# Prologue reschedule: start the first convolution before the last four weight blocks are transposed, with new PSUM banks, staging buffers and warm-up counts for those blocks

A Trainium2 kernel in raw Bass, reviewed for correctness before it was run.

## The reference

~~~python
import numpy as np
import jax
import jax.numpy as jnp
def _softmax(x, axis=-1):
    return jax.nn.softmax(x, axis=axis)
def _gelu(x):
    return jax.nn.gelu(x, approximate=True)
def _silu(x):
    return jax.nn.silu(x)
def _sigmoid(x):
    return jax.nn.sigmoid(x)
def _layernorm(x, axis=-1, eps=1e-05):
    m = jnp.mean(x, axis=axis, keepdims=True)
    v = jnp.var(x, axis=axis, keepdims=True)
    return (x - m) / jnp.sqrt(v + eps)
def _scatter_add(tgt, idx, src, axis=0):
    return tgt.at[idx].add(src)
def _segment_sum(src, seg, n):
    return jax.ops.segment_sum(src, seg, n)
kernel_name = 'mk_adaln_ffn_d1_seqx_r4_71960d'
def setup_inputs(seed: int=0):
    np.random.seed(seed)
    _w = jnp.asarray
    def _rec_inputs():
        import jax
        import jax.numpy as jnp
        _rk = jax.random.key(seed)
        x = -0.000125 + 0.9999 * jax.random.normal(jax.random.fold_in(_rk, 1), (64, 64, 1024), jnp.float32)
        _lenS = 64 - jax.random.randint(jax.random.fold_in(_rk, 7), (64,), 0, max(1, 64 // 4) + 1, jnp.int32)
        _lenS2 = 64 - jax.random.randint(jax.random.fold_in(_rk, 8), (64,), 0, max(1, 64 // 4) + 1, jnp.int32)
        cond_128 = 0.0061147 + 1.02565 * jax.random.normal(jax.random.fold_in(_rk, 11), (64, 128), jnp.float32)
        fside_S_0 = -0.022604 + 0.987366 * jax.random.normal(jax.random.fold_in(_rk, 12), (64,), jnp.float32)
        return (x, cond_128, fside_S_0)
    x, cond_128, fside_S_0 = _rec_inputs()
    def _L0_cond_setup():
        import jax, jax.numpy as jnp
        import numpy as np
        from jax import lax
        N, C_IN, L = (32, 64, 1024)
        C_OUT, K, GROUPS = (64, 9, 4)
        C_DIM, PAD, STRIDE = (128, 4, 1)
        key = jax.random.key(seed)
        k1, k2, k3, k4, k5 = jax.random.split(key, 5)
        x = jax.random.normal(k1, (N, C_IN, L), dtype=jnp.float32)
        c = jax.random.normal(k2, (N, C_DIM), dtype=jnp.float32)
        weight = jax.random.normal(k3, (C_OUT, C_IN // GROUPS, K), dtype=jnp.float32)
        c_weight = jax.random.normal(k4, (C_OUT, C_DIM), dtype=jnp.float32)
        bias = jax.random.normal(k5, (C_OUT,), dtype=jnp.float32)
        return {'x': x, 'c': c, 'weight': weight, 'c_weight': c_weight, 'bias': bias}
    _L0_cond_all = _L0_cond_setup()
    _L0_cond_in = {k: v for k, v in _L0_cond_all.items() if k in ('weight', 'c_weight')}
    del _L0_cond_all
    def _L0_ffn_setup():
        import jax, jax.numpy as jnp
        import numpy as np
        C_CLAMP = 0.5
        EPS = 1e-06
        key = jax.random.key(seed)
        ks = jax.random.split(key, 6)
        B_, S, D, O, R, E = (4, 512, 1024, 1024, 16, 8)
        x = jax.random.normal(ks[0], (B_, S, D), dtype=jnp.float32)
        W = jax.random.normal(ks[1], (O, D), dtype=jnp.float32) * (1.0 / np.sqrt(D))
        b = jax.random.normal(ks[2], (O,), dtype=jnp.float32) * 0.01
        A = jax.random.normal(ks[3], (E, D, R), dtype=jnp.float32) * (1.0 / np.sqrt(D))
        Bm = jax.random.normal(ks[4], (E, R, O), dtype=jnp.float32) * (1.0 / np.sqrt(R))
        p_scores = jax.random.uniform(ks[5], (E,), dtype=jnp.float32)
        return {'x': x, 'W': W, 'b': b, 'A': A, 'B': Bm, 'p_scores': p_scores}
    _L0_ffn_all = _L0_ffn_setup()
    _L0_ffn_in = {k: v for k, v in _L0_ffn_all.items() if k in ('W', 'b', 'A', 'B', 'p_scores')}
    del _L0_ffn_all
    return {'x': x, 'cond_128': cond_128, 'fside_S_0': fside_S_0, 'L0_cond_weight': _L0_cond_in['weight'], 'L0_cond_c_weight': _L0_cond_in['c_weight'], 'L0_ffn_W': _L0_ffn_in['W'], 'L0_ffn_b': _L0_ffn_in['b'], 'L0_ffn_A': _L0_ffn_in['A'], 'L0_ffn_B': _L0_ffn_in['B'], 'L0_ffn_p_scores': _L0_ffn_in['p_scores']}
def reference(x, cond_128, fside_S_0, L0_cond_weight, L0_cond_c_weight, L0_ffn_W, L0_ffn_b, L0_ffn_A, L0_ffn_B, L0_ffn_p_scores):
    import jax
    import jax.numpy as jnp
    def _L0_cond_ref(x, c, weight, c_weight, bias):
        import jax, jax.numpy as jnp
        import numpy as np
        from jax import lax
        N, C_IN, L = (32, 64, 1024)
        C_OUT, K, GROUPS = (64, 9, 4)
        C_DIM, PAD, STRIDE = (128, 4, 1)
        out = lax.conv_general_dilated(x, weight, window_strides=(STRIDE,), padding=[(PAD, PAD)], dimension_numbers=('NCH', 'OIH', 'NCH'), feature_group_count=GROUPS)
        ctx = jnp.einsum('nd,od->no', c, c_weight)
        out = out + ctx[:, :, None] + bias[None, :, None]
        return out
    def _L0_ffn_ref(x, W, b, A, B, p_scores):
        import jax, jax.numpy as jnp
        import numpy as np
        C_CLAMP = 0.5
        EPS = 1e-06
        z = jnp.einsum('bsd,od->bso', x, W) + b
        u = jnp.einsum('bsd,edr->ebsr', x, A)
        m = jnp.einsum('ebsr,ero,e->bso', u, B, p_scores)
        norm_z = jnp.linalg.norm(z, axis=-1, keepdims=True)
        norm_m = jnp.linalg.norm(m, axis=-1, keepdims=True)
        gamma = jnp.minimum(C_CLAMP * norm_z / (norm_m + EPS), 1.0)
        return z + gamma * m
    x = x + _L0_ffn_ref(_L0_cond_ref(x, cond_128, L0_cond_weight, L0_cond_c_weight, fside_S_0), L0_ffn_W, L0_ffn_b, L0_ffn_A, L0_ffn_B, L0_ffn_p_scores)
    return x
_drawn_inputs = setup_inputs
def setup_inputs(seed=0):
    import zlib
    import numpy as np
    out = dict(_drawn_inputs(seed))
    spreads = {}
    factors = {'L0_ffn_b': 64.0}
    for name, (base, spread) in spreads.items():
        noise = np.random.default_rng([zlib.crc32(name.encode()), seed]).standard_normal(out[name].shape)
        drawn = base * np.exp(spread * noise) if base else spread * noise
        out[name] = jnp.asarray(drawn.astype(out[name].dtype))
    for name, factor in factors.items():
        out[name] = (out[name] * factor).astype(out[name].dtype)
    return out
~~~

## The kernel before

This version passed the check below.

~~~python
from contextlib import ExitStack
import concourse.bass as bass
from concourse import mybir
F32 = mybir.dt.float32
F32R = mybir.dt.float32r
BF16 = mybir.dt.bfloat16
ALU = mybir.AluOpType
ACT = mybir.ActivationFunctionType
AX_X = mybir.AxisListType.X
P = 128
BANK = 512
C_CLAMP = 0.5
EPS = 1e-6
def build(nc, x, cond, bias, conv_w, cond_w, ffn_w, ffn_b, ffn_a, ffn_bm, p_scores, out):
    N, C, L = x.shape
    CO, CI, K = conv_w.shape
    G = C // CI
    OG = CO // G
    PAD = K // 2
    S = P // CI
    J = L // S
    D = cond.shape[1]
    O = ffn_w.shape[0]
    E, _, R = ffn_a.shape
    ER = E * R
    NB = 4
    W2 = NB * C // P
    NT = NB // W2
    STEPS = N // NB
    XP = L + PAD
    JE = J + 2
    OB = O // P
    H = O // BANK
    SLOTS = 2 * S + S - 1
    Q0 = S // 4
    JB = J // 32
    KT = JB * Q0
    assert KT == S and J == P and OG * S == P and ER == P and S == 2 * PAD and H == 2 and G == NB == 4
    x_tiles = x.rearrange("(t w n) c l -> (t w) (n c) l", w=W2, n=NT)
    out_tiles = out.rearrange("(t w n) c l -> (t w) (n c) l", w=W2, n=NT)
    with ExitStack() as ctx:
        def sb(name, shape, dt=F32):
            return ctx.enter_context(nc.sbuf_tensor(name, shape, dt))
        def sem(name):
            return ctx.enter_context(nc.semaphore(name))
        wt_hi, wt_lo = (sb(f"wt_{h}", [P, S, O], F32R) for h in ("hi", "lo"))
        a_hi, a_lo = (sb(f"a_{h}", [P, S, ER], F32R) for h in ("hi", "lo"))
        pb_hi, pb_lo = (sb(f"pb_{h}", [P, O], F32R) for h in ("hi", "lo"))
        toep_hi, toep_lo = (sb(f"toep_{h}", [P, G, 2, P], F32R) for h in ("hi", "lo"))
        row_add = sb("row_add", [P, G, N])
        b_rows = sb("b_rows", [P, O])
        x_in = sb("x_in", [P, W2, XP])
        x_keep = sb("x_keep", [P, 2, W2, L])
        xq = sb("xq", [P, W2 * L])
        xe = sb("xe", [P, W2 * L])
        xs_hi, xs_lo = (sb(f"xs_{h}", [P, NB, G, JE], F32R) for h in ("hi", "lo"))
        y = sb("y", [P, 2, NB, J])
        yt = sb("yt", [P, 2, NB, J])
        yT_hi, yT_lo = (sb(f"yT_{h}", [P, 2, KT, W2 * P], F32R) for h in ("hi", "lo"))
        u_hi, u_lo = (sb(f"u_{h}", [P, W2 * P], F32R) for h in ("hi", "lo"))
        zb = sb("zb", [P, W2, O])
        squares = sb("squares", [P, O // 2])
        ident = sb("ident", [P, P])
        half = sb("half", [P, 2])
        ssq = sb("ssq", [P, W2, 2])
        norms = sb("norms", [P, W2, 2])
        den = sb("den", [P, W2])
        rden = sb("rden", [P, W2])
        gamma = sb("gamma", [P, W2])
        conv_nat = xe[0:CO, 0:CI * K]
        w_pad = sb("w_pad", [CO, SLOTS, CI])
        cond_nat = xe[0:N, CI * K:CI * K + D]
        cond_w_nat = xe[0:CO, CI * K + D:CI * K + 2 * D]
        w_spare = sb("w_spare", [P, BANK])
        condT = sb("condT", [D, N + CO])
        bias_nat = sb("bias_nat", [1, CO])
        p_nat = sb("p_nat", [1, E])
        p_wide = sb("p_wide", [1, ER])
        ones = sb("ones", [1, N])
        p_col = sb("p_col", [P, 1])
        wide = yt[:, :, :, :].rearrange("p b n j -> p b (n j)").rearrange("p b (g q o) -> p b g q o", g=G, q=S)
        cw_wide, bias_wide = wide[:, 0, :, :, :], wide[0:1, 1, :, :, :]
        a_nat = y[:, :, :, :].rearrange("p c n j -> p (c n j)").rearrange("p (e q r) -> p e q r", e=E, q=S)
        b_nat = zb[:, 1, :]
        w_slots = [zb[:, 0, :], zb[:, 1, :], x_keep[:, 0, 0, :], x_keep[:, 0, 1, :],
                   x_keep[:, 1, 0, :], x_keep[:, 1, 1, :], b_rows[:, :]]
        w_sorted = [v.rearrange("p (k x) -> p k x", k=KT // 2)
                    for v in (w_spare[:, :], squares[:, :], yt[:, 0, :, :].rearrange("p n j -> p (n j)"),
                              yt[:, 1, :, :].rearrange("p n j -> p (n j)"))]
        z_ps = ctx.enter_context(nc.psum_tensor("z_ps", [P, H, BANK], F32))
        m_ps = ctx.enter_context(nc.psum_tensor("m_ps", [P, H, BANK], F32))
        conv_ps = [ctx.enter_context(nc.psum_tensor(f"conv_ps{i}", [P, BANK], F32)) for i in range(3)]
        side = ctx.enter_context(nc.psum_tensor("side", [P, BANK], F32))
        toep_ps, a_ps = conv_ps[0:2], [conv_ps[2], side]
        w_banks = [z_ps[:, 0, :], z_ps[:, 1, :], m_ps[:, 0, :], m_ps[:, 1, :]]
        small_loaded, b_rows_loaded = sem("small_loaded"), sem("b_rows_loaded")
        a_loaded, b_loaded = sem("a_loaded"), sem("b_loaded")
        w_loaded = [sem(f"w_loaded{i}") for i in range(OB)]
        ident_zero, ident_ready, w_pad_zero, w_pad_ready = (
            sem(s) for s in ("ident_zero", "ident_ready", "w_pad_zero", "w_pad_ready"))
        consts_set = sem("consts_set")
        cond_turned, cond_copied, widened, toep_placed, rows_summed, rows_copied = (
            sem(s) for s in ("cond_turned", "cond_copied", "widened", "toep_placed", "rows_summed", "rows_copied"))
        toep_hi_ready, toep_ready = sem("toep_hi_ready"), sem("toep_ready")
        pool_sorted, act_sorted = sem("pool_sorted"), sem("act_sorted")
        w_turned, w_hi_ready, w_ready, w_late_ready = (
            sem(s) for s in ("w_turned", "w_hi_ready", "w_ready", "w_late_ready"))
        a_permuted, a_hi_ready, a_ready, pb_scaled, pb_hi_ready, pb_ready = (
            sem(s) for s in ("a_permuted", "a_hi_ready", "a_ready", "pb_scaled", "pb_hi_ready", "pb_ready"))
        conv_done, u_done, z_done, m_done = sem("conv_done"), sem("u_done"), sem("z_done"), sem("m_done")
        x_edge_hi, x_hi_ready, y_hi_ready, u_hi_ready, squared = (
            sem(s) for s in ("x_edge_hi", "x_hi_ready", "y_hi_ready", "u_hi_ready", "squared"))
        x_ended, x_turned, x_back, x_edge_lo, x_cleared = (
            sem(s) for s in ("x_ended", "x_turned", "x_back", "x_edge_lo", "x_cleared"))
        x_kept, x_lo_ready, conv_biased, y_turned, y_lo_ready, u_lo_ready = (
            sem(s) for s in ("x_kept", "x_lo_ready", "conv_biased", "y_turned", "y_lo_ready", "u_lo_ready"))
        z_biased, gamma_steps, out_ready = sem("z_biased"), sem("gamma_steps"), sem("out_ready")
        z_free, m_free = sem("z_free"), sem("m_free")
        x_added, norms_ready = sem("x_added"), sem("norms_ready")
        exchanged = sem("exchanged")
        x_loaded = [sem(f"x_loaded{w}") for w in range(W2)]
        stored = [[sem(f"stored{s}{w}") for w in range(W2)] for s in range(2)]
        block = ctx.enter_context(nc.Block())
        def steps(engine, step):
            with engine.Fori(0, STEPS // 2 - 1) as pair:
                step(pair * 2 + 1, 1, pair + 1)
                step(pair * 2 + 2, 0, pair + 1)
            step(STEPS - 1, 1, STEPS // 2)
        def is_last(t):
            return isinstance(t, int) and t == STEPS - 1
        def lower(v):
            return v[0:P // 2]
        def x_half(g0):
            return xq[:, :].rearrange("p (a jb g0 jf) -> p a g0 jb jf", jb=JB, g0=2, jf=32)[:, :, g0, :, :]
        x_column0 = lower(xq[:, :].rearrange("p (a jb g0 jf) -> p a g0 jb jf", jb=JB, g0=2, jf=32)[:, :, :, 0, 0])
        def xs_parts(v, g0):
            return v[:, :, :, 0:J].rearrange("p n (gp g0) (jb jf) -> p (n gp) g0 jb jf", g0=2, jf=32)[:, :, g0, :, :]
        def xs_last(v):
            return lower(v[:, :, :, J].rearrange("p n (gp g0) -> p (n gp) g0", g0=2))
        def toep_part(c, q0):
            hi, lo = (v[:, :, c, :].rearrange("p g (qq q0 o) -> p g qq q0 o", qq=4, q0=Q0)[:, :, :, q0, :]
                      for v in (toep_hi, toep_lo))
            nat = toep_ps[c][:, :].rearrange("p (q0 qq g o) -> p q0 g qq o", q0=Q0, qq=4, g=G)
            return hi, lo, nat[:, q0, :, :, :]
        POOL_SORTS, ACT_SORTS = (1, 3, 5, 7, 9, 11, 13), (0, 2, 4, 6, 8, 10, 12, 14, 15)
        def sorted_by(k):
            for sorts, signal in ((POOL_SORTS, pool_sorted), (ACT_SORTS, act_sorted)):
                if k in sorts:
                    return signal, sorts.index(k) + 1
        W_LATE = 2 * OB - 4
        def w_bank(k):
            return w_banks[k % 4 if k < W_LATE else 2 + k % 2]
        def bank_left(k):
            return (w_ready if k < W_LATE else w_hi_ready), k + 1
        def w_whole(k):
            w, a = divmod(k - W_LATE, 2)
            return x_keep[:, 1, w, a * BANK:(a + 1) * BANK].rearrange("p (q o) -> p q o", q=4)
        def w_part(v, k):
            ob, h = divmod(k, 2)
            return v[:, 4 * h:4 * h + 4, ob * P:(ob + 1) * P]
        def sort_w(engine, copy, k):
            ob, h = divmod(k, 2)
            engine.wait_ge(w_loaded[ob], 16)
            if k in (2, 3):
                engine.wait_ge(rows_summed, 1)
            if k >= len(w_sorted):
                engine.wait_ge(w_turned, k - len(w_sorted) + 1)
            for a in range(2):
                jb = 2 * h + a
                part = w_slots[ob % len(w_slots)][:, jb * 32 * S:(jb + 1) * 32 * S].rearrange("p (jf q) -> p q jf", q=S)
                dst = w_sorted[k % len(w_sorted)][:, a * Q0:(a + 1) * Q0, :].rearrange(
                    "p k (qq jf) -> p (k qq) jf", qq=4)
                last = copy(dst, part)
            last.then_inc(sorted_by(k)[0], 1)
        def add_x(engine, f, par, w):
            engine.wait_ge(z_biased, 4 * f + 2 * w + 2)
            engine.tensor_tensor(x_keep[:, par, w, :], x_keep[:, par, w, :], zb[:, w, :],
                                 ALU.add).then_inc(x_added, 1)
        @block.sync
        def _(sp):
            def load_x(tile, w):
                sp.dma_start(x_in[:, w, PAD:XP],
                             x_tiles[bass.ds(tile, 1), :, :].rearrange("a p l -> (a p) l")
                             ).then_inc(x_loaded[w], 16)
            def snapped(value):
                return value if isinstance(value, int) else sp.snap(value)
            def load_w(ob):
                sp.dma_start(w_slots[ob % len(w_slots)], ffn_w[ob * P:(ob + 1) * P, :]).then_inc(w_loaded[ob], 16)
            for w in range(W2):
                sp.sem_inc(stored[1][w], 16)
            for w in range(W2):
                load_x(w, w)
            sp.dma_start(conv_nat, conv_w.rearrange("o i k -> o (i k)")).then_inc(small_loaded, 16)
            sp.dma_start(cond_nat, cond).then_inc(small_loaded, 16)
            sp.dma_start(cond_w_nat, cond_w).then_inc(small_loaded, 16)
            sp.dma_start(bias_nat[:, :], bias.rearrange("(a o) -> a o", a=1)).then_inc(small_loaded, 16)
            sp.dma_start(p_nat[:, :], p_scores.rearrange("(a e) -> a e", a=1)).then_inc(small_loaded, 16)
            for ob in range(len(w_slots)):
                load_w(ob)
                if ob == OB // 2 - 1:
                    sp.dma_start(a_nat, ffn_a.rearrange("e (j q) r -> j e q r", q=S)).then_inc(a_loaded, 16)
            def load_next(t, w):
                tile, turned, kept = (snapped(v) for v in (W2 * t + W2 + w, 4 * t + 2 * w + 2, W2 * t + w + 1))
                sp.wait_ge(x_turned, turned)
                sp.wait_ge(x_kept, kept)
                load_x(tile, w)
            def exchange(t):
                first = isinstance(t, int) and t == 0
                turned, free = (snapped(v) for v in (4 * t + 4, t))
                sp.wait_ge(x_turned, turned)
                if not first:
                    sp.wait_ge(x_back, free)
                for a in range(4):
                    for b in range(4):
                        src = xq[32 * a:32 * a + 32, :].rearrange("p (w b x) -> p w b x", w=W2, b=4)
                        dst = xe[32 * b:32 * b + 32, :].rearrange("p (w a x) -> p w a x", w=W2, a=4)
                        sp.dma_start(dst[:, :, a, :], src[:, :, b, :]).then_inc(exchanged, 16)
            sp.wait_ge(cond_turned, 1)
            sp.wait_ge(w_pad_ready, 1)
            exchange(0)
            sp.wait_ge(w_turned, 2)
            load_w(OB - 1)
            for w in range(W2):
                load_next(0, w)
            sp.wait_ge(w_turned, 4)
            sp.dma_start(b_nat, ffn_bm.rearrange("e r o -> (e r) o")).then_inc(b_loaded, 16)
            sp.wait_ge(w_turned, 14)
            sp.dma_start(b_rows[:, :], ffn_b.rearrange("(a o) -> a o", a=1).partition_broadcast(P)
                         ).then_inc(b_rows_loaded, 16)
            def store(f, par, w):
                tile, whole = (snapped(v) for v in (W2 * f + w, W2 * f + w + 1))
                sp.wait_ge(out_ready, whole)
                sp.dma_start(out_tiles[bass.ds(tile, 1), :, :].rearrange("a p l -> (a p) l"),
                             x_keep[:, par, w, :]).then_inc(stored[par][w], 16)
            exchange(1)
            with sp.Fori(0, STEPS // 2 - 1) as pair:
                for par in (1, 0):
                    t = pair * 2 + (2 - par)
                    for w in range(W2):
                        load_next(t, w)
                    exchange(t + 1)
                    for w in range(W2):
                        store(t - 1, 1 - par, w)
            for w in range(W2):
                store(STEPS - 2, 0, w)
            for w in range(W2):
                store(STEPS - 1, 1, w)
            for w in range(W2):
                sp.wait_ge(stored[0][w], 16 * (STEPS // 2))
                sp.wait_ge(stored[1][w], 16 * (STEPS // 2) + 16)
        WARM0, WARM1, WARM2, WARM3 = 26, 16, 8, 20
        @block.tensor
        def _(pe):
            def three(ps, pairs, first=True, last=True):
                for i, (lh, ll, rh, rl) in enumerate(pairs):
                    for k, (a, b) in enumerate(((lh, rh), (lh, rl), (ll, rh))):
                        mm = pe.matmul(ps, a, b, start=(first and i == 0 and k == 0),
                                       stop=(last and i == len(pairs) - 1 and k == 2))
                return mm
            def conv(t, g):
                first = isinstance(t, int) and t == 0
                if g == 0:
                    pe.wait_ge(x_lo_ready, W2 * t + W2)
                if g == 3:
                    pe.wait_ge(conv_biased, 4 * t + 1)
                elif not first:
                    pe.wait_ge(conv_biased, 4 * t - 4 + (4, 2, 3)[g])
                three(conv_ps[g % 3][:, :].rearrange("p (n j) -> p n j", n=NB),
                      [(toep_hi[:, g, c, :], toep_lo[:, g, c, :],
                        xs_hi[:, :, g, c:c + J], xs_lo[:, :, g, c:c + J]) for c in range(2)]
                      ).then_inc(conv_done, 1)
            def u(f, par):
                pe.wait_ge(y_lo_ready, 4 * f + 4)
                three(side[:, 0:W2 * P],
                      [(a_hi[:, q, :], a_lo[:, q, :], yT_hi[:, par, q, :], yT_lo[:, par, q, :])
                       for q in range(KT)]).then_inc(u_done, 1)
            def z(f, par, w, h, part):
                if part == 0:
                    if h == H - 1:
                        pe.wait_ge(w_late_ready, 4)
                    pe.wait_ge(z_free, 4 * f + 2 * w + h + 1)
                rows, cols = slice(w * P, (w + 1) * P), slice(h * BANK, (h + 1) * BANK)
                mm = three(z_ps[:, h, :],
                           [(yT_hi[:, par, q, rows], yT_lo[:, par, q, rows],
                             wt_hi[:, q, cols], wt_lo[:, q, cols]) for q in (2 * part, 2 * part + 1)],
                           first=(part == 0), last=(part == 3))
                if part == 3:
                    mm.then_inc(z_done, 1)
            def m(f, w):
                if w == 0:
                    pe.wait_ge(pb_ready, 1)
                    pe.wait_ge(u_lo_ready, f + 1)
                pe.wait_ge(m_free, W2 * f + w + 1)
                rows = slice(w * P, (w + 1) * P)
                for h in range(H):
                    cols = slice(h * BANK, (h + 1) * BANK)
                    mm = three(m_ps[:, h, :],
                               [(u_hi[:, rows], u_lo[:, rows], pb_hi[:, cols], pb_lo[:, cols])])
                mm.then_inc(m_done, 1)
            def keep_warm(count):
                for _ in range(count):
                    pe.transpose(w_banks[0][:, 0:P], ident[:, :], ident[:, :])
            pe.wait_ge(ident_ready, 1)
            keep_warm(WARM0)
            pe.wait_ge(small_loaded, 16 * 5)
            pe.transpose(side[:, 0:N], cond_nat, ident[0:N, 0:N])
            pe.transpose(side[:, N:N + CO], cond_w_nat, ident[0:CO, 0:CO]).then_inc(cond_turned, 1)
            keep_warm(WARM1)
            pe.wait_ge(cond_copied, 1)
            pe.wait_ge(widened, 3)
            pe.wait_ge(consts_set, 1)
            for g in range(G):
                pe.matmul(side[:, N * g:N * (g + 1)], cw_wide[:, g, :, :].rearrange("d q o -> d (q o)"),
                          condT[:, 0:N], start=True, stop=False)
                pe.matmul(side[:, N * g:N * (g + 1)],
                          bias_wide[:, g, :, :].rearrange("d q o -> d (q o)"), ones[:, :],
                          start=False, stop=True)
            pe.matmul(a_ps[0][:, 0:2], p_wide[:, :], ones[:, 0:2], start=True, stop=True).then_inc(rows_summed, 1)
            def place_toep(c):
                pe.wait_ge(w_pad_ready, 1)
                for q in range(S):
                    first = S * c + S - 1 - q
                    mm = pe.matmul(toep_ps[c][:, q * CO:(q + 1) * CO],
                                   w_pad[:, first:first + S, :].rearrange("o k i -> o (k i)"),
                                   ident[0:CO, 0:CO], start=True, stop=True)
                mm.then_inc(toep_placed, 1)
            def permute_a(part):
                for jb in (2 * part, 2 * part + 1):
                    for q0 in range(Q0):
                        kt = jb * Q0 + q0
                        cols = slice(kt % 4 * ER, (kt % 4 + 1) * ER)
                        for qq in range(4):
                            mm = pe.matmul(a_ps[part][32 * qq:32 * qq + 32, cols], ident[:, 32 * jb:32 * jb + 32],
                                           a_nat[:, :, 4 * q0 + qq, :], start=True, stop=True)
                mm.then_inc(a_permuted, 1)
            def turn_w(k):
                pe.wait_ge(*sorted_by(k))
                if k >= 4:
                    pe.wait_ge(*bank_left(k - 4 if k < W_LATE else k - 2))
                for a in range(4):
                    tr = pe.transpose(w_bank(k)[:, a * P:(a + 1) * P], w_sorted[k % len(w_sorted)][:, a, :],
                                      ident[:, :])
                tr.then_inc(w_turned, 1)
            for k in range(8):
                turn_w(k)
                if k in (1, 3):
                    place_toep(k // 2)
            pe.wait_ge(a_loaded, 16)
            pe.wait_ge(rows_copied, 1)
            for part in range(2):
                permute_a(part)
            for k in range(8, 2 * OB):
                turn_w(k)
            keep_warm(WARM2)
            pe.wait_ge(toep_ready, 2)
            pe.wait_ge(a_ready, 2)
            for g in range(G):
                conv(0, g)
            keep_warm(WARM3)
            pe.wait_ge(w_ready, W_LATE)
            def step(t, par, turn):
                f, fp = t - 1, 1 - par
                u(f, fp)
                for part in range(4):
                    z(f, fp, 0, 0, part)
                for part in range(3):
                    z(f, fp, 0, 1, part)
                conv(t, 0)
                z(f, fp, 0, 1, 3)
                m(f, 0)
                conv(t, 1)
                z(f, fp, 1, 0, 0)
                conv(t, 2)
                z(f, fp, 1, 0, 1)
                conv(t, 3)
                for part in range(2, 4):
                    z(f, fp, 1, 0, part)
                for part in range(4):
                    z(f, fp, 1, 1, part)
                m(f, 1)
            steps(pe, step)
            u(STEPS - 1, 1)
            for w in range(W2):
                for h in range(H):
                    if (w, h) == (W2 - 1, H - 1):
                        m(STEPS - 1, w)
                    for part in range(4):
                        z(STEPS - 1, 1, w, h, part)
                if w < W2 - 1:
                    m(STEPS - 1, w)
        @block.scalar
        def _(act):
            def copy(dst, src):
                return act.activation(dst, src, ACT.Copy)
            def x_edge_high(t):
                act.wait_ge(x_back, t + 1)
                if not (isinstance(t, int) and t == 0):
                    act.wait_ge(conv_done, 4 * t)
                copy(xs_last(xs_hi), x_column0).then_inc(x_edge_hi, 1)
            def x_high(t, g0):
                act.wait_ge(x_cleared, t + 1)
                copy(xs_parts(xs_hi, g0), x_half(g0)).then_inc(x_hi_ready, 1)
            def y_high(t, par, g):
                act.wait_ge(y_turned, 4 * t + g + 1)
                yv = yT_hi[:, par, :, :].rearrange("p k (n g o) -> p g n k o", n=NB, g=G)
                copy(yv[:, g, :, :, :],
                     yt[:, g % 2, :, :].rearrange("p n (k o) -> p n k o", k=KT)).then_inc(y_hi_ready, 1)
            def u_high(f):
                act.wait_ge(u_done, f + 1)
                copy(u_hi[:, :], side[:, 0:W2 * P]).then_inc(u_hi_ready, 1)
            def square_z(f, w, after_m=False):
                if after_m:
                    act.wait_ge(squared, 4 * f + 2 * w + 1)
                act.wait_ge(z_biased, 4 * f + 2 * w + 2)
                act.activation(squares[:, :].bitcast(BF16), zb[:, w, :], ACT.Square,
                               accum_out=ssq[:, w, 0:1]).then_inc(squared, 1)
            def square_m(f, w, after_z=True):
                act.wait_ge(squared, 4 * f + 2 * w + after_z)
                act.wait_ge(m_done, W2 * f + w + 1)
                act.activation(squares[:, :].bitcast(BF16), m_ps[:, :, :].rearrange("p h c -> p (h c)"), ACT.Square,
                               accum_out=ssq[:, w, 1:2]).then_inc(squared, 1)
            def w_high(k):
                act.wait_ge(w_turned, k + 1)
                if k >= W_LATE:
                    copy(w_whole(k), w_bank(k).rearrange("p (q o) -> p q o", q=4))
                copy(w_part(wt_hi, k), w_bank(k).rearrange("p (q o) -> p q o", q=4)).then_inc(w_hi_ready, 1)
            def sort(k):
                sort_w(act, copy, k)
            def a_high(part):
                act.wait_ge(a_permuted, part + 1)
                copy(a_hi[:, 4 * part:4 * part + 4, :],
                     a_ps[part][:, :].rearrange("p (k x) -> p k x", x=ER)).then_inc(a_hi_ready, 1)
            def bias_conv(g):
                act.wait_ge(conv_done, g + 1)
                if g >= 2:
                    act.wait_ge(y_turned, g - 1)
                for n in range(NB):
                    last = act.activation(y[:, g % 2, n, :], conv_ps[g % 3][:, n * J:(n + 1) * J], ACT.Identity,
                                          bias=row_add[:, g, n:n + 1])
                last.then_inc(conv_biased, 1)
            def toep_high(c):
                act.wait_ge(toep_placed, c + 1)
                for q0 in range(Q0):
                    hi, _, nat = toep_part(c, q0)
                    last = copy(hi, nat)
                last.then_inc(toep_hi_ready, 1)
            act.wait_ge(cond_turned, 1)
            copy(condT[:, :], side[0:D, 0:N + CO]).then_inc(cond_copied, 1)
            act.wait_ge(cond_copied, 1)
            copy(cw_wide[:, :, :, :],
                 condT[:, N:N + CO].rearrange("d (g o) -> d g o", g=G).unsqueeze(2)
                 .to_broadcast([D, G, S, OG])).then_inc(widened, 1)
            act.wait_ge(small_loaded, 16 * 5)
            copy(bias_wide[:, :, :, :],
                 bias_nat[:, :].rearrange("a (g o) -> a g o", g=G).unsqueeze(2)
                 .to_broadcast([1, G, S, OG])).then_inc(widened, 1)
            copy(p_wide[:, :].rearrange("a (e r) -> a e r", e=E),
                 p_nat[:, :].unsqueeze(2).to_broadcast([1, E, R])).then_inc(widened, 1)
            act.wait_ge(w_pad_zero, 1)
            copy(w_pad[:, S - 1:S - 1 + K, :],
                 conv_nat.rearrange("o (i k) -> o k i", k=K)).then_inc(w_pad_ready, 1)
            sort(0)
            act.wait_ge(rows_summed, 1)
            copy(row_add[:, :, :], side[:, 0:G * N].rearrange("p (g n) -> p g n", g=G))
            copy(p_col[:, :], a_ps[0][:, 0:1]).then_inc(rows_copied, 1)
            for ob in range(4):
                sort(2 * ob + 2)
                w_high(2 * ob)
                w_high(2 * ob + 1)
                if ob < 2:
                    toep_high(ob)
            for w in range(W2):
                act.wait_ge(x_loaded[w], 16)
                copy(x_keep[:, 0, w, :], x_in[:, w, PAD:XP]).then_inc(x_kept, 1)
            for part in range(2):
                a_high(part)
            sort(10)
            x_edge_high(0)
            w_high(8)
            x_high(0, 0)
            w_high(9)
            sort(12)
            x_high(0, 1)
            w_high(10)
            w_high(11)
            sort(14)
            w_high(12)
            w_high(13)
            sort(15)
            bias_conv(0)
            bias_conv(1)
            y_high(0, 0, 0)
            bias_conv(2)
            y_high(0, 0, 1)
            w_high(14)
            bias_conv(3)
            y_high(0, 0, 2)
            y_high(0, 0, 3)
            w_high(15)
            act.wait_ge(b_loaded, 16)
            act.activation(b_nat, b_nat, ACT.Copy, scale=p_col[:, :]).then_inc(pb_scaled, 1)
            act.wait_ge(pb_scaled, 1)
            copy(pb_hi[:, :], b_nat).then_inc(pb_hi_ready, 1)
            x_edge_high(1)
            for g0 in range(2):
                x_high(1, g0)
            def step(t, par, turn):
                f = t - 1
                u_high(f)
                square_z(f, 0)
                y_high(t, par, 0)
                square_m(f, 0)
                for g in range(1, G):
                    y_high(t, par, g)
                square_z(f, 1)
                square_m(f, 1)
                if not is_last(t):
                    x_edge_high(t + 1)
                    for g0 in range(2):
                        x_high(t + 1, g0)
            steps(act, step)
            u_high(STEPS - 1)
            square_z(STEPS - 1, 0)
            square_m(STEPS - 1, 0)
            square_m(STEPS - 1, 1, after_z=False)
            square_z(STEPS - 1, 1, after_m=True)
        @block.vector
        def _(dve):
            def rest(dst, whole, high):
                return dve.tensor_tensor(dst, whole, high.bitcast(F32), ALU.subtract)
            def keep_x(t, par, w, stores):
                dve.wait_ge(x_loaded[w], 16 * t + 16)
                dve.wait_ge(stored[par][w], 16 * stores)
                dve.tensor_copy(x_keep[:, par, w, :], x_in[:, w, PAD:XP]).then_inc(x_kept, 1)
            def turn_x(t):
                first = isinstance(t, int) and t == 0
                for w in range(W2):
                    dve.wait_ge(x_loaded[w], 16 * t + 16)
                dve.tensor_copy(x_in[:, :, 0:PAD], x_in[:, :, L:XP]).then_inc(x_ended, 1)
                dve.wait_ge(x_ended, t + 1)
                if not first:
                    dve.wait_ge(x_lo_ready, 2 * t)
                for w in range(W2):
                    rows = x_in[:, w, 0:L].rearrange("p (jb jf sp s0) -> p s0 sp jb jf", jf=32, sp=4, s0=2)
                    turned = xq[:, w * L:(w + 1) * L].rearrange("p (b g0 s0 i) -> p s0 b g0 i", g0=2, s0=2, i=CI)
                    for s0 in range(2):
                        dve.transpose(turned[:, s0, :, :, :], rows[:, s0, :, :, :]).then_inc(x_turned, 1)
            def turn_back(t):
                dve.wait_ge(exchanged, 256 * t + 256)
                dve.transpose(xq[:, :], xe[:, :]).then_inc(x_back, 1)
            def x_edge_low(t):
                dve.wait_ge(x_edge_hi, t + 1)
                rest(xs_last(xs_lo), x_column0, xs_last(xs_hi)).then_inc(x_edge_lo, 1)
                dve.wait_ge(x_edge_lo, t + 1)
                dve.memset(x_column0, 0.0).then_inc(x_cleared, 1)
            def x_low(t, g0):
                dve.wait_ge(x_hi_ready, 2 * t + g0 + 1)
                rest(xs_parts(xs_lo, g0), x_half(g0), xs_parts(xs_hi, g0)).then_inc(x_lo_ready, 1)
            def conv_bias(t, g):
                dve.wait_ge(conv_done, 4 * t + g + 1)
                dve.wait_ge(y_turned, 4 * t + g - 1)
                dve.tensor_tensor(y[:, g % 2, :, :],
                                  conv_ps[g % 3][:, :].rearrange("p (n j) -> p n j", n=NB),
                                  row_add[:, g, bass.ds(t * NB, NB)].unsqueeze(2).to_broadcast([P, NB, J]),
                                  ALU.add).then_inc(conv_biased, 1)
            def turn_y(t, g):
                first = isinstance(t, int) and t == 0
                dve.wait_ge(conv_biased, 4 * t + g + 1)
                if not first or g >= 2:
                    dve.wait_ge(y_lo_ready, 4 * t + g - 1)
                dve.transpose(yt[:, g % 2, :, :].rearrange("p n j -> p (n j)"),
                              y[:, g % 2, :, :].rearrange("p n j -> p (n j)")).then_inc(y_turned, 1)
            def y_low(t, par, g):
                dve.wait_ge(y_hi_ready, 4 * t + g + 1)
                lo, hi = (v[:, par, :, :].rearrange("p k (n g o) -> p g n k o", n=NB, g=G)[:, g, :, :, :]
                          for v in (yT_lo, yT_hi))
                rest(lo, yt[:, g % 2, :, :].rearrange("p n (k o) -> p n k o", k=KT), hi).then_inc(y_lo_ready, 1)
            def biased_turned(t, g):
                conv_bias(t, g)
                turn_y(t, g)
            def u_low(f):
                dve.wait_ge(u_hi_ready, f + 1)
                rest(u_lo[:, :], side[:, 0:W2 * P], u_hi[:, :]).then_inc(u_lo_ready, 1)
            def z_bias(f, w, h):
                dve.wait_ge(z_done, 4 * f + 2 * w + h + 1)
                cols = slice(h * BANK, (h + 1) * BANK)
                dve.tensor_tensor(zb[:, w, cols], z_ps[:, h, :], b_rows[:, cols],
                                  ALU.add).then_inc(z_biased, 1)
                dve.wait_ge(z_biased, 4 * f + 2 * w + h + 1)
                dve.sem_inc(z_free, 1)
            def finish(f, par, w):
                tile = W2 * f + w
                dve.wait_ge(norms_ready, tile + 1)
                dve.tensor_scalar(den[:, w:w + 1], norms[:, w, 1:2], EPS, 1 / C_CLAMP,
                                  ALU.add, ALU.mult).then_inc(gamma_steps, 1)
                dve.wait_ge(gamma_steps, 3 * tile + 1)
                dve.reciprocal(rden[:, w:w + 1], den[:, w:w + 1]).then_inc(gamma_steps, 1)
                dve.wait_ge(gamma_steps, 3 * tile + 2)
                dve.tensor_scalar(gamma[:, w:w + 1], norms[:, w, 0:1], rden[:, w:w + 1], 1.0,
                                  ALU.mult, ALU.min).then_inc(gamma_steps, 1)
                dve.wait_ge(gamma_steps, 3 * tile + 3)
                dve.wait_ge(x_added, tile + 1)
                dve.scalar_tensor_tensor(x_keep[:, par, w, :], m_ps[:, :, :].rearrange("p h c -> p (h c)"),
                                         gamma[:, w:w + 1], x_keep[:, par, w, :],
                                         ALU.mult, ALU.add).then_inc(out_ready, 1)
                dve.wait_ge(out_ready, tile + 1)
                dve.sem_inc(m_free, 1)
            dve.sem_inc(z_free, 2)
            dve.sem_inc(m_free, 1)
            dve.memset(xs_hi[P // 2:P, :, :, J].bitcast(F32), 0.0)
            dve.memset(xs_lo[P // 2:P, :, :, J].bitcast(F32), 0.0)
            dve.memset(half[:, :], 0.5)
            dve.memset(ones[:, :], 1.0).then_inc(consts_set, 1)
            turn_x(0)
            def w_low(k):
                dve.wait_ge(w_hi_ready, k + 1)
                rest(w_part(wt_lo, k), w_bank(k).rearrange("p (q o) -> p q o", q=4),
                     w_part(wt_hi, k)).then_inc(w_ready, 1)
            def a_low(part):
                dve.wait_ge(a_hi_ready, part + 1)
                cols = (slice(None), slice(4 * part, 4 * part + 4))
                rest(a_lo[cols], a_ps[part][:, :].rearrange("p (k x) -> p k x", x=ER), a_hi[cols]
                     ).then_inc(a_ready, 1)
            def toep_low(c):
                dve.wait_ge(toep_hi_ready, c + 1)
                for q0 in range(Q0):
                    hi, lo, nat = toep_part(c, q0)
                    last = rest(lo, nat, hi)
                last.then_inc(toep_ready, 1)
            for k in range(8):
                w_low(k)
                if k in (1, 3):
                    toep_low(k // 2)
            turn_back(0)
            for part in range(2):
                a_low(part)
            x_edge_low(0)
            w_low(8)
            x_low(0, 0)
            w_low(9)
            x_low(0, 1)
            w_low(10)
            w_low(11)
            turn_x(1)
            turn_y(0, 0)
            for g in range(1, G):
                turn_y(0, g)
                y_low(0, 0, g - 1)
            y_low(0, 0, G - 1)
            dve.wait_ge(pb_hi_ready, 1)
            rest(pb_lo[:, :], b_nat, pb_hi[:, :]).then_inc(pb_ready, 1)
            dve.wait_ge(b_rows_loaded, 16)
            dve.wait_ge(w_late_ready, 4)
            turn_back(1)
            x_edge_low(1)
            for g0 in range(2):
                x_low(1, g0)
            def step(t, par, turn):
                f = t - 1
                for w in range(W2):
                    keep_x(t, par, w, turn)
                u_low(f)
                z_bias(f, 0, 0)
                if not is_last(t):
                    turn_x(t + 1)
                biased_turned(t, 0)
                z_bias(f, 0, 1)
                biased_turned(t, 1)
                y_low(t, par, 0)
                biased_turned(t, 2)
                y_low(t, par, 1)
                finish(f, 1 - par, 0)
                biased_turned(t, 3)
                y_low(t, par, 2)
                y_low(t, par, 3)
                z_bias(f, 1, 0)
                z_bias(f, 1, 1)
                if not is_last(t):
                    turn_back(t + 1)
                    x_edge_low(t + 1)
                finish(f, 1 - par, 1)
                if not is_last(t):
                    for g0 in range(2):
                        x_low(t + 1, g0)
            steps(dve, step)
            u_low(STEPS - 1)
            for w in range(W2):
                for h in range(H):
                    z_bias(STEPS - 1, w, h)
                if w == W2 - 1:
                    add_x(dve, STEPS - 1, 1, w)
                finish(STEPS - 1, 1, w)
        @block.gpsimd
        def _(pool):
            def roots(f, w):
                pool.wait_ge(squared, 4 * f + 2 * w + 2)
                pool.tensor_tensor(norms[:, w, :], ssq[:, w, :], half[:, :], ALU.pow).then_inc(norms_ready, 1)
            pool.memset(w_pad[:, :, :], 0.0).then_inc(w_pad_zero, 1)
            pool.memset(ident[:, :], 0.0).then_inc(ident_zero, 1)
            pool.wait_ge(ident_zero, 1)
            pool.affine_select(out=ident[:, :], in_=ident[:, :], compare_op=ALU.not_equal, fill=1.0, base=0,
                               pattern=[[-1, P]], channel_multiplier=1).then_inc(ident_ready, 1)
            for k in POOL_SORTS:
                sort_w(pool, pool.tensor_copy, k)
            for k in range(W_LATE, 2 * OB):
                pool.wait_ge(w_hi_ready, k + 1)
                pool.tensor_tensor(w_part(wt_lo, k), w_whole(k),
                                   w_part(wt_hi, k).bitcast(F32), ALU.subtract).then_inc(w_late_ready, 1)
            pool.wait_ge(consts_set, 1)
            with pool.Fori(0, STEPS // 2 - 1) as pair:
                for par in (1, 0):
                    t = pair * 2 + (2 - par)
                    for w in range(W2):
                        add_x(pool, t - 1, 1 - par, w)
                        roots(t - 1, w)
            for f, par in ((STEPS - 2, 0), (STEPS - 1, 1)):
                for w in range(W2):
                    if (f, w) != (STEPS - 1, W2 - 1):
                        add_x(pool, f, par, w)
                    roots(f, w)
_INS = ["x", "cond_128", "fside_S_0", "L0_cond_weight", "L0_cond_c_weight", "L0_ffn_W", "L0_ffn_b",
        "L0_ffn_A", "L0_ffn_B", "L0_ffn_p_scores"]
def kernel(**inputs):
    import numpy as np
    import concourse.bacc as bacc
    from concourse.bass_utils import run_bass_kernel_spmd
    nc = bacc.Bacc("TRN2", target_bir_lowering=False, num_devices=1)
    arrays, args = {}, []
    for name in _INS:
        a = np.ascontiguousarray(inputs[name])
        arrays[f"in_{name}"] = a
        args.append(nc.dram_tensor(f"in_{name}", a.shape, mybir.dt.from_np(a.dtype), kind="ExternalInput").ap())
    shape = inputs["x"].shape
    out = nc.dram_tensor("out", shape, F32, kind="ExternalOutput").ap()
    build(nc, *args, out)
    r = run_bass_kernel_spmd(nc, [arrays], core_ids=[0])
    return r.results[0]["out"]
~~~

## The change

The change shortens the prologue by letting step 0's convolution start before the last four half-blocks of `ffn_w` are transposed. Blocks 12 to 15 get PSUM banks of their own (`z_ps[:, 1]`, both `m_ps` banks and `conv_ps[1]`), and blocks 14 and 15 are sorted into `x_keep`, so `yt` is free sooner for the convolution output. ScalarE and VectorE are reordered so that the x split comes first and the late weight copies come last. The warm-up counts are retuned to keep TensorE busy across the new gaps.

~~~diff
--- before.py
+++ after.py
@@ -148,28 +148,32 @@
                 if k in sorts:
                     return signal, sorts.index(k) + 1
         W_LATE = 2 * OB - 4
         def w_bank(k):
-            return w_banks[k % 4 if k < W_LATE else 2 + k % 2]
-        def bank_left(k):
-            return (w_ready if k < W_LATE else w_hi_ready), k + 1
+            return w_banks[k % 4] if k < W_LATE else (w_banks[1:] + [conv_ps[1]])[k - W_LATE]
+        def w_bank_free(k):
+            if k < W_LATE:
+                return w_ready, k - 3
+            return (w_ready, k - 2) if k < 2 * OB - 1 else (conv_biased, 2)
         def w_whole(k):
             w, a = divmod(k - W_LATE, 2)
             return x_keep[:, 1, w, a * BANK:(a + 1) * BANK].rearrange("p (q o) -> p q o", q=4)
+        def w_in_order(k):
+            return w_sorted[k % 4] if k < 2 * OB - 2 else w_whole(k)
         def w_part(v, k):
             ob, h = divmod(k, 2)
             return v[:, 4 * h:4 * h + 4, ob * P:(ob + 1) * P]
         def sort_w(engine, copy, k):
             ob, h = divmod(k, 2)
             engine.wait_ge(w_loaded[ob], 16)
             if k in (2, 3):
                 engine.wait_ge(rows_summed, 1)
-            if k >= len(w_sorted):
-                engine.wait_ge(w_turned, k - len(w_sorted) + 1)
+            if k >= 4:
+                engine.wait_ge(w_turned, k - 3 if k < 2 * OB - 2 else W_LATE)
             for a in range(2):
                 jb = 2 * h + a
                 part = w_slots[ob % len(w_slots)][:, jb * 32 * S:(jb + 1) * 32 * S].rearrange("p (jf q) -> p q jf", q=S)
-                dst = w_sorted[k % len(w_sorted)][:, a * Q0:(a + 1) * Q0, :].rearrange(
+                dst = w_in_order(k)[:, a * Q0:(a + 1) * Q0, :].rearrange(
                     "p k (qq jf) -> p (k qq) jf", qq=4)
                 last = copy(dst, part)
             last.then_inc(sorted_by(k)[0], 1)
         def add_x(engine, f, par, w):
@@ -247,9 +251,9 @@
                 store(STEPS - 1, 1, w)
             for w in range(W2):
                 sp.wait_ge(stored[0][w], 16 * (STEPS // 2))
                 sp.wait_ge(stored[1][w], 16 * (STEPS // 2) + 16)
-        WARM0, WARM1, WARM2, WARM3 = 26, 16, 8, 20
+        WARM0, WARM1, WARM2, WARM3 = 26, 16, 24, 16
         @block.tensor
         def _(pe):
             def three(ps, pairs, first=True, last=True):
                 for i, (lh, ll, rh, rl) in enumerate(pairs):
@@ -335,12 +339,11 @@
                 mm.then_inc(a_permuted, 1)
             def turn_w(k):
                 pe.wait_ge(*sorted_by(k))
                 if k >= 4:
-                    pe.wait_ge(*bank_left(k - 4 if k < W_LATE else k - 2))
+                    pe.wait_ge(*w_bank_free(k))
                 for a in range(4):
-                    tr = pe.transpose(w_bank(k)[:, a * P:(a + 1) * P], w_sorted[k % len(w_sorted)][:, a, :],
-                                      ident[:, :])
+                    tr = pe.transpose(w_bank(k)[:, a * P:(a + 1) * P], w_in_order(k)[:, a, :], ident[:, :])
                 tr.then_inc(w_turned, 1)
             for k in range(8):
                 turn_w(k)
                 if k in (1, 3):
@@ -348,15 +351,19 @@
             pe.wait_ge(a_loaded, 16)
             pe.wait_ge(rows_copied, 1)
             for part in range(2):
                 permute_a(part)
-            for k in range(8, 2 * OB):
+            for k in range(8, W_LATE):
                 turn_w(k)
             keep_warm(WARM2)
             pe.wait_ge(toep_ready, 2)
             pe.wait_ge(a_ready, 2)
             for g in range(G):
                 conv(0, g)
+                if g < 2:
+                    turn_w(W_LATE + g)
+            for k in (14, 15):
+                turn_w(k)
             keep_warm(WARM3)
             pe.wait_ge(w_ready, W_LATE)
             def step(t, par, turn):
                 f, fp = t - 1, 1 - par
@@ -475,29 +482,27 @@
             for part in range(2):
                 a_high(part)
             sort(10)
             x_edge_high(0)
+            x_high(0, 0)
+            x_high(0, 1)
             w_high(8)
-            x_high(0, 0)
             w_high(9)
             sort(12)
-            x_high(0, 1)
+            bias_conv(0)
             w_high(10)
             w_high(11)
             sort(14)
-            w_high(12)
-            w_high(13)
-            sort(15)
-            bias_conv(0)
             bias_conv(1)
             y_high(0, 0, 0)
+            sort(15)
             bias_conv(2)
             y_high(0, 0, 1)
-            w_high(14)
             bias_conv(3)
             y_high(0, 0, 2)
             y_high(0, 0, 3)
-            w_high(15)
+            for k in range(W_LATE, 2 * OB):
+                w_high(k)
             act.wait_ge(b_loaded, 16)
             act.activation(b_nat, b_nat, ACT.Copy, scale=p_col[:, :]).then_inc(pb_scaled, 1)
             act.wait_ge(pb_scaled, 1)
             copy(pb_hi[:, :], b_nat).then_inc(pb_hi_ready, 1)
@@ -631,18 +636,18 @@
                 w_low(k)
                 if k in (1, 3):
                     toep_low(k // 2)
             turn_back(0)
+            x_edge_low(0)
+            for part in range(2):
+                x_low(0, part)
             for part in range(2):
                 a_low(part)
-            x_edge_low(0)
             w_low(8)
-            x_low(0, 0)
             w_low(9)
-            x_low(0, 1)
+            turn_x(1)
             w_low(10)
             w_low(11)
-            turn_x(1)
             turn_y(0, 0)
             for g in range(1, G):
                 turn_y(0, g)
                 y_low(0, 0, g - 1)
~~~

## The check

The check is the build for the chip, then a run in the instruction-level simulator with its race detector on. The run must end, and the outputs must be finite and agree with the reference within bounds. The ways it can end:

A. it passes
B. a data race: two accesses to the same memory (SBUF, PSUM or DRAM) that nothing orders, a PSUM bank conflict among them
C. a semaphore race: a wait that different increments can meet, or an increment or clear that is not ordered with a wait and can change what the wait sees
D. deadlock or hang: instructions wait on each other for ever, whether the build finds the cycle, the simulator stops, or the run times out
E. NaN or inf turns up in an output or on the way
F. wrong values: finite, but they differ from the reference by more than the check allows
G. a read of memory that was never written or still holds another tile's data, or an access out of bounds
H. the build refuses the kernel: no space, an operand or instruction that the hardware rules do not allow, or a check of the builder such as low-precision accumulation
I. the chip stops the program with an error

## The review, before the run

Sizes: S = KT = 8, OB = 8, W_LATE = 12, STEPS = 16, and `w_banks` = z0, z1, m0, m1.

**Least trusted place: `keep_warm(WARM2)`.** The helper is unchanged and writes `w_banks[0][:, 0:P]`, which is columns 0 to 127 of z0. The change moves what precedes it: `for k in range(8, W_LATE): turn_w(k)` now ends at k = 11.
- Block 8 lives in z0 (8 % 4 = 0). Its readers are `w_high(8)` on ScalarE and `w_low(8)` on VectorE.
- Before the change, the loop ran to 15. `turn_w(12)` waited for `w_ready` 11, so `w_low(8)` had finished before the warm-up.
- Now the strongest drain wait before the warm-up is in `turn_w(11)`: `(w_ready, k - 3)` = 8. That covers `w_low(0..7)` only.
- `sorted_by(11)` is `pool_sorted` >= 6, and that sort waits for `w_turned` >= 8, besides its load in `w_loaded`. `sorted_by(10)` is `act_sorted` >= 6, and `sort(10)` precedes `w_high(8)` on ScalarE.
- The waits on `toep_ready` and `a_ready` come after the warm-up.
- In the other direction, `w_high(8)` waits for `w_turned` >= 9, which `turn_w(8)` already supplies.

So nothing orders 24 TensorE writes into z0 against the ScalarE and VectorE reads of block 8. The new ScalarE order widens the window: both `x_high(0, …)` now precede `w_high(8)`. They depend on `turn_back(0)`, which follows `w_low(7)`.

The warm-up probably lands first or overlaps. The PSUM page of the Trainium skill says a TensorE write and another engine's read in one bank and quadrant collide. Even without overlap, the q = 0 slice of block 8 would become the identity, and 128 output columns would be badly wrong.

**Other banks.**
- Block 12 in z1 waits for `w_ready` 10 (block 9). Block 13 in m0 waits for 11 (block 10). Block 14 in m1 waits for 12 (block 11). All match the previous owners.
- Block 15 in `conv_ps[1]` waits for `conv_biased` >= 2, which is `bias_conv(1)`, the reader of `conv(0, 1)`.
- `conv(1, 1)` overwrites that bank after z's `w_late_ready` >= 4 wait, which implies `w_hi_ready` 16. z1 and m0/m1 are covered by the same wait.
- `keep_warm(WARM3)` writes z0 after `turn_w(14)` saw `w_ready` 12, so it is safe.

**Staging buffers.**
- Sorts 14 and 15 write `x_keep[:, 1, 1]`, which was the slot of ob = 5. They wait for `w_turned` >= 12, so sorts 10 and 11 have read it. `w_high(14)` and `w_high(15)` overwrite it only after their own transposes.
- `x_keep[:, 1, 0]` held ob = 4, whose sorts 8 and 9 are done.
- `yt` was last staging for blocks 10 and 11. `turn_y(0, 0)` follows `w_low(11)`, so it is ordered.
- `w_whole` and `w_sorted` views are both [P, 4, 128], so shapes agree.

**Deadlock.**
- `turn_w(12)` needs `w_low(9)`, and `w_high(9)` precedes `bias_conv(0)` on ScalarE.
- `turn_w(13)` needs `w_high(10)`, which follows `bias_conv(0)`. That needs only `conv(0, 0)`, issued earlier.
- `sort(14)` and `sort(15)` need `w_turned` 12, reached before the convolutions.
- `conv(0, 3)` needs `conv_biased` 1. `turn_w(15)` needs `act_sorted` 9 and `conv_biased` 2. Neither depends on later TensorE work.
- `turn_x(1)` before `w_low(10)` needs the second x loads, which depend on early ScalarE copies. No cycle was found.

**Semaphores.** `w_turned` still totals 16, `w_ready` 12, `w_late_ready` 4 and `act_sorted` 9. Increment sources are unchanged.

**x split.** `turn_x(1)` still follows `x_lo_ready` >= 2, so `xq` is not overwritten early.

**Numerics and build.** No new dtypes or operand forms appear. Block 15's fp32 transposes fill one 2 KiB bank.

Chances: A 4%, B 86%, C 1%, D 2%, E 1%, F 5%, G 0.5%, H 0.3%, I 0.2%.

Forecast: B

## The result

The version failed with a data race.

~~~text
PsumBankConflict: PSUM bank conflict (core 0): Activation READ(z_ps) and the earlier PE WRITE(z_ps) both use PSUM bank 0, partitions 0-31, and nothing orders them: the earlier instruction is PE instruction #162 and engine Activation is only synchronized with PE instructions through #137. Two engines may not access one 2048-byte PSUM bank within the same 32-partition quadrant at the same time, reads included and whether or not their bytes overlap (here partitions 0-127 on PE and 0-127 on Activation): the bank is one single-ported RAM per partition and the hardware does not arbitrate. On trn2 the NEFF runs to completion and NRT reports TRAINIUM_NC_ERROR_TYPE_PSUM_COLLISION (NRT_EXEC_COMPLETED_WITH_ERR, code 1004), a colliding read can return corrupted data and a colliding Activation or DVE write is mostly dropped; measured for every pairing of a PE write, an Activation read or write and a DVE read or write in one block, clean across quadrants and across banks. Order the two with a semaphore wait, or put them on different banks. (neuron-cc's scheduler fences such pairs, in a pass concourse does not run; Tile serializes the accesses to each PSUM bank.)
Prior Instruction I-463 :  PE Matmult out=[dt.float32@z_ps_set:[[1024, 128], [1, 128]]] in=[dt.float32@ident_set:[[128, 128], [1, 128]], dt.float32@ident_set:[[128, 128], [1, 128]]] start_tensor_calc=True stop_tensor_calc=True is_transpose=True tile_size=(128, 128) tile_position=(0, 0) 
Current Instruction I-1338 : ACT Activation wait:S[w_turned]>=9 out=[dt.float32r@wt_hi_set+512:[[8192, 128], [1024, 4], [1, 128]]] in=[dt.float32@z_ps_set:[[1024, 128], [1, 512]], 0, 1, 0] func=ActivationFunctionType.Copy  update:S[w_hi_ready]++1
~~~

## The repair

A later version passed the same check. Against the failing version:

~~~diff
--- before.py
+++ after.py
@@ -301,15 +301,15 @@
                     mm = three(m_ps[:, h, :],
                                [(u_hi[:, rows], u_lo[:, rows], pb_hi[:, cols], pb_lo[:, cols])])
                 mm.then_inc(m_done, 1)
-            def keep_warm(count):
+            def keep_warm(bank, count):
                 for _ in range(count):
-                    pe.transpose(w_banks[0][:, 0:P], ident[:, :], ident[:, :])
+                    pe.transpose(bank[:, 0:P], ident[:, :], ident[:, :])
             pe.wait_ge(ident_ready, 1)
-            keep_warm(WARM0)
+            keep_warm(w_banks[0], WARM0)
             pe.wait_ge(small_loaded, 16 * 5)
             pe.transpose(side[:, 0:N], cond_nat, ident[0:N, 0:N])
             pe.transpose(side[:, N:N + CO], cond_w_nat, ident[0:CO, 0:CO]).then_inc(cond_turned, 1)
-            keep_warm(WARM1)
+            keep_warm(w_banks[0], WARM1)
             pe.wait_ge(cond_copied, 1)
             pe.wait_ge(widened, 3)
             pe.wait_ge(consts_set, 1)
@@ -354,8 +354,8 @@
                 permute_a(part)
             for k in range(8, W_LATE):
                 turn_w(k)
-            keep_warm(WARM2)
             pe.wait_ge(toep_ready, 2)
+            keep_warm(conv_ps[0], WARM2)
             pe.wait_ge(a_ready, 2)
             for g in range(G):
                 conv(0, g)
@@ -363,8 +363,8 @@
                     turn_w(W_LATE + g)
             for k in (14, 15):
                 turn_w(k)
-            keep_warm(WARM3)
             pe.wait_ge(w_ready, W_LATE)
+            keep_warm(w_banks[0], WARM3)
             def step(t, par, turn):
                 f, fp = t - 1, 1 - par
                 u(f, fp)
~~~

## Why

**The fault.** Block 8 of `ffn_w` is transposed into bank 0 of `z_ps`, because `w_banks[k % 4]` with k = 8 gives `z_ps[:, 0, :]`. Two later instructions read it there: `w_high(8)` on ScalarE and `w_low(8)` on VectorE. `keep_warm` writes the first 128 columns of the same bank through `pe.transpose(w_banks[0][:, 0:P], ident[:, :], ident[:, :])`.

The failing version keeps the call `keep_warm(WARM2)` but ends the loop before it at `for k in range(8, W_LATE):`, that is at k = 11. In the kernel before the change, the loop ran on to 15. There `turn_w(12)` waited for `w_ready` 11, so `w_low(10)`, and with it `w_low(8)` and `w_high(8)`, was over before the warm-up began.

Now the strongest such wait before the warm-up is in `turn_w(11)`: `w_ready` of 11 − 3 = 8, which covers `w_low(0)` to `w_low(7)`. Block 8 has lost its guard by one count. The waits for `toep_ready` and `a_ready` stand after the call, and would not cover block 8 anyway, since `toep_low` and `a_low` precede `w_low(8)` on VectorE.

**The message.** The reader waits for `w_turned` >= 9 and writes `wt_hi` at offset 512. That is `w_part(wt_hi, 8)`, so it is `w_high(8)`.

The PE numbers fit a count from one of matmuls and transposes only:
- 26 (WARM0) + 2 + 16 (WARM1) + 9 (row sums and `p_wide`) = 53
- 32 for `turn_w(0)` to `turn_w(7)`, 16 for the Toeplitz blocks and 32 for `permute_a` bring it to 133
- `turn_w(8)` ends at #137, which is the last instruction that `w_turned` 9 vouches for
- `turn_w(9)` to `turn_w(11)` end at #149, and the 24 warm-up transposes are #150 to #173

So #162 is the thirteenth warm-up transpose. Its printed operands, `ident` twice and 128 columns of `z_ps`, agree. The new ScalarE order, with both `x_high(0, …)` calls ahead of `w_high(8)`, puts the read later in ScalarE's program but is not what removed the ordering.

**The repair.** The line that cures it is `keep_warm(conv_ps[0], WARM2)`. The `WARM2` warm-up no longer touches `z_ps`, so nothing writes bank 0 between `turn_w(8)` and the end of `w_low(8)`. This removes the conflicting access; it does not merely quiet the check.

The new bank held `toep_ps[0]`. Placing the call after `pe.wait_ge(toep_ready, 2)` puts it after both Toeplitz parts have been read. `conv(0, 0)` then starts its group there with `start=True`, and `bias_conv(0)` reads only after `conv_done`. The move may be stricter than needed: `turn_w(11)`'s `w_ready` 8 already comes from a VectorE instruction later in code than `toep_low(1)`. No run of the new bank without the move is shown.

Moving WARM3 behind `pe.wait_ge(w_ready, W_LATE)` has no part in the cure. `turn_w(14)` has already waited for `w_ready` 12. For WARM0 and WARM1 only the signature changes.

**Not settled.** The message names one conflict, and the same race against `w_low(8)` was not reported. No output values were shown.

## On a chip

The fault is there on a chip too, though its effect depends on timing. The Trainium skill's page on PSUM says that a TensorE write meeting a ScalarE or VectorE read in one bank and quadrant raises a collision error (status 1004) and that the read mostly returns wrong data. By the code, even without overlap, warm-up writes that land before the reads of block 8 replace its first 128 × 128 piece with the identity; no chip run is shown.

## The review in hindsight

The review named the fault and the letter. What decided it was checking a call whose own lines had not changed. It asked which wait before `keep_warm(WARM2)` still proved bank 0 empty, and found `w_ready` 8 where block 8 needs 9. It also worked out the other direction, that `w_high(8)` waits only for `w_turned` >= 9, and that is the exact synchronization point in the tool's message.

Its closing of WARM3, that `turn_w(14)` had seen `w_ready` 12, also holds: the repair's move of that call only repeats a wait already made. Its statement that "The warm-up probably lands first or overlaps" agrees with the message, which calls the PE write the earlier one. Its prediction of an identity slice in the weights follows from the code, but no printed value confirms it.

## What to carry to other kernels

When work is moved out from in front of an instruction, list the waits that moved with it. An unchanged instruction after that point may have been relying on them. Dummy TensorE work that only keeps the clock up still writes a PSUM bank, so check it like any other write: who last used the bank, and which count proves that every reader is done. Compare that count with the number the last reader produces, since here 8 against 9 was the whole fault.
